# A change to a kernel

A Trainium2 kernel in raw Bass. Each change is traced through the code before it is run; then its result is given, and at the end why.

## The inputs

The reference program's inputs, by name, type and shape:

~~~text
x: float32 [8, 128, 512]
itok_B_0_7: int32 [8]
itok_B_0_2: int32 [8]
L0_cond_W: float32 [512, 512]
L0_cond_Wr: float32 [8, 512]
L0_cond_A: float32 [8, 16, 512]
L0_cond_B: float32 [8, 512, 16]
L0_attn_in_proj_w: float32 [18560, 512]
L0_attn_conv_w: float32 [10240, 1, 4]
L0_attn_conv_b: float32 [10240]
L0_attn_dt_bias: float32 [128]
L0_attn_A_log: float32 [128]
L0_attn_D: float32 [128]
L0_attn_norm_weight: float32 [8192]
L0_attn_out_proj_w: float32 [512, 8192]
L0_cond2_W: float32 [512, 512]
L0_cond2_lora_A: float32 [5, 512, 32]
L0_cond2_lora_B_w: float32 [512, 32]
L0_ffn_rmsnorm_weight: float32 [512]
L0_ffn_Wg: float32 [1376, 512]
L0_ffn_Wu: float32 [1376, 512]
L0_ffn_Wd: float32 [512, 1376]
~~~

## The kernel

This version passes the check below. Parts that the changes do not touch are left out, as marked.

~~~python
import concourse.bass as bass
from concourse import mybir
from contextlib import ExitStack
F32 = mybir.dt.float32
F32R = mybir.dt.float32r
BF16 = mybir.dt.bfloat16
I32 = mybir.dt.int32
ALU = mybir.AluOpType
ACT = mybir.ActivationFunctionType
AX = mybir.AxisListType
P = 128
NB, SEQ, DM = 8, 128, 512
TOK = NB * SEQ
HALF = TOK // 2
KT = DM // P
NH, HP = 128, 64
NG, NS = 8, 128
INTER = NH * HP
CT = INTER // P
GT = CT // NG
TAPS = 4
PAD = TAPS - 1
NCONV = 2 * NG + CT
NW = 1 + 2 * NG + 2 * CT
NE, RC = 8, 16
NL, RL = 5, 32
FF = 1376
FT = (FF + P - 1) // P
FP = FT * P
FR = FF - (FT - 1) * P
GU = 4 * (NG - 2)
DT = DM // P
CHUNKS = [(0, 512), (512, 512), (1024, FF - 1024)]
QMAX = 127.0
ROUND = 12582912.0
ROUTE_DIFF = 15
# ... lines 37 to 43 stand in the diff
def cut(start, size):
    return slice(start, start + size) if isinstance(start, int) else bass.ds(start, size)
def need(eng, sem, count):
    if isinstance(count, int) and count <= 0:
        return
    eng.wait_ge(sem, count)
def build(nc, x_tok, x_t, lang_ids, label_ids, cond_wt, cond_rt, cond_at, cond_bt, in_w, conv_w, conv_b,
          dt_bias, a_log, d_col, norm_col, out_wt, cond2_wt, lora_at, lora_bt, rms_w, w_gate_up, w_down, out):
    ctx = ExitStack()
    with ctx:
        place = [(nc.sbuf_base + 63) // 64 * 64]
        def room(nbytes):
            at = place[0]
            place[0] += (nbytes + 31) // 32 * 32
            assert place[0] <= nc.sbuf_usable_end, place[0]
            return at
        def sb(name, shape, dt, at=None):
            size = 2 if dt == BF16 else 4
            for n in shape[1:]:
                size *= n
            return nc.alloc_sbuf_tensor_at(name, shape, dt, offset=room(size) if at is None else at)
        def sem(name):
            return ctx.enter_context(nc.semaphore(name))
        ident = sb("ident", [P, P], F32)
        keep_ge = sb("keep_ge", [P, SEQ], F32)
        keep_gt = sb("keep_gt", [P, HALF], BF16)
# ... lines 70 to 74 left out
        dcol = sb("dcol", [P, CT], F32)
        ncol = sb("ncol", [P, CT], F32)
# ... lines 77 to 88 left out
        h_hi = sb("h_hi", [P, KT, TOK], F32R)
        h_lo = sb("h_lo", [P, KT, TOK], F32R)
        dts = sb("dts", [P, NB, NH], F32)
        rows = sb("rows", [3 * 2 * GT, TOK], BF16)
        rows_next = sb("rows_next", [3 * 2 * GT, TOK], BF16, at_gu)
        at_xg = room(4 * GT * TOK)
        xg = sb("xg", [P, GT, TOK], F32, at_xg)
        at_xh = place[0]
        xh = [sb(f"xh{i}", [P, GT // 2, P], F32R) for i in range(2)]
        xl = [sb(f"xl{i}", [P, GT // 2, P], F32R) for i in range(2)]
        at_wo = place[0]
        wo_hi = sb("wo_hi", [P, GT // 2, DM], F32R)
        wo_lo = sb("wo_lo", [P, GT // 2, DM], F32R)
        wo_raw = [sb(f"wo_raw{i}", [P, DM], F32) for i in range(2)]
        at_wraw = place[0]
        w_raw = [sb(f"w_raw{i}", [P, KT, P], F32) for i in range(2)]
        w_hi = [sb(f"w_hi{i}", [P, KT, P], F32R) for i in range(2)]
        w_lo = [sb(f"w_lo{i}", [P, KT, P], F32R) for i in range(2)]
        pre0 = sb("pre0", [P, NB, PAD + SEQ], F32)
        cv0 = sb("cv0", [P, TOK], F32)
        hs = [sb(f"hs{i}", [P, TOK], F32) for i in range(2)]
        at_gate = room(4 * TOK)
        gate = sb("gate", [P, TOK], F32, at_gate)
        X = sb("X", [P, NB, P], F32)
        at_lm = room(8 * TOK)
# ... lines 114 to 120 stand in the diff
        cv = [cv0, sb("cv1", [P, TOK], F32, at_gate)]
        xT = sb("xT", [P, KT, TOK], F32, at_xg)
        cwt = sb("cwt", [P, KT, DM], F32, at_xg + 4 * KT * TOK)
        cat_ = sb("cat", [P, KT, P], F32, at_xg + 4 * KT * (TOK + DM))
        cbt = sb("cbt", [P, DM], F32, at_xg + 4 * KT * (TOK + DM + P))
        crt = sb("crt", [P, KT, NE], F32, at_xg + 4 * KT * (TOK + DM + P) + 4 * DM)
        gexp = sb("gexp", [P, NB, NE, RC], F32, at_wo)
        gts = sb("gts", [P, TOK], F32, at_wo + 4 * TOK)
        Hg = sb("Hg", [P, TOK], F32, at_wo + 8 * TOK)
# ... lines 130 to 138 left out
        au, ex, lg, u = (sb(n, [P, TOK], F32, at_xg + 4 * TOK * i) for i, n in enumerate(["au", "ex", "lg", "u"]))
        one_e, back, inv, zero = (sb(n, [P, TOK], F32, at_xg + 4 * TOK * (4 + i))
                                  for i, n in enumerate(["one_e", "back", "inv", "zero"]))
        sp = sb("sp", [P, TOK], F32, at_lm)
        xa = sb("xa", [P, TOK], F32, at_lm + 4 * TOK)
        parts = sb("parts", [P, 3, TOK], BF16, at_wo)
        hpar = sb("hpar", [P, 4], F32, at_s + 4 * NB * 14)
        wd_raw = sb("wd_raw", [P, FP], F32, at_xg)
        wd_q = sb("wd_q", [P, FP], BF16, at_wo + 6 * TOK)
        wd_t = sb("wd_t", [P, FT, P], BF16, at_wo + 6 * TOK + 2 * FP)
# ... lines 149 to 161 left out
        rms_s = fb("rms_s", [P, DM], F32)
        c2wt = fb("c2wt", [P, KT, DM], F32)
        lat = fb("lat", [P, KT, NL * RL], F32)
        lbt = fb("lbt", [RL, DM], F32)
        assert at_f[0] <= main_from + 4 * (NG * TOK + 2 * KT * TOK)
        at_f[0] = at_wraw
# ... lines 168 to 170 left out
        low = fb("low", [P, RL], F32)
# ... lines 172 to 180 left out
        q2 = fb("q2", [P, FP], BF16)
        q2t = fb("q2t", [P, FT, P], BF16)
        of = fb("of", [P, DM], F32)
        assert at_f[0] <= nc.sbuf_usable_end
        gu_dram = nc.dram_tensor("gu_dram", [P, GU, KT, P], BF16).ap()
        wd_dram = nc.dram_tensor("wd_dram", [P, FT, DM], BF16).ap()
        ws_dram = nc.dram_tensor("ws_dram", [GU + DT, P], F32).ap()
        seg_rows = nc.dram_tensor("seg_rows", [3, NH, TOK], BF16).ap()
        psA = ctx.enter_context(nc.psum_tensor("psA", [P, TOK], F32))
        psB = ctx.enter_context(nc.psum_tensor("psB", [P, TOK], F32))
        psC = ctx.enter_context(nc.psum_tensor("psC", [P, TOK], F32))
# ... lines 192 to 198 stand in the diff
        wo_loaded = [sem("wo_loaded0"), sem("wo_loaded1")]
        rows_loaded, rows_kept, seg_stored = sem("rows_loaded"), sem("rows_kept"), sem("seg_stored")
        consts = sem("consts")
        dve_consts = sem("dve_consts")
        logits_done, route = sem("logits_done"), sem("route")
        route_exp, gexp_done = sem("route_exp"), sem("gexp_done")
        low_done, gt_done, gt_copied, hg_done = sem("low_done"), sem("gt_done"), sem("gt_copied"), sem("hg_done")
        h_done, h_hi_done, h_lo_done = sem("h_done"), sem("h_hi_done"), sem("h_lo_done")
        dt_done, dt_act, dt_dve, dtT_done, dts_done = (sem("dt_done"), sem("dt_act"), sem("dt_dve"), sem("dtT_done"),
# ... lines 208 to 213 left out
        xt_ready, x_done, gate_ready, gate_done = sem("xt_ready"), sem("x_done"), sem("gate_ready"), sem("gate_done")
        y_ready, y_done, xg_done, sq_steps = sem("y_ready"), sem("y_done"), sem("xg_done"), sem("sq_steps")
        ssq_ready, var_done, rms_done = sem("ssq_ready"), sem("var_done"), sem("rms_done")
        wo_scaled, wo_hi_done, wo_lo_done = sem("wo_scaled"), sem("wo_hi_done"), sem("wo_lo_done")
        xh_done, xl_done, o_ready, acc_done = sem("xh_done"), sem("xl_done"), sem("o_ready"), sem("acc_done")
        stored = sem("stored")
        wd_loaded, wd_steps, wdt_ready, wdt_done = (sem("wd_loaded"), sem("wd_steps"), sem("wdt_ready"),
                                                    sem("wdt_done"))
        turned_stored = sem("turned_stored")
# ... lines 223 to 229 stand in the diff
        norm_steps, q1t_ready, q1t_done = sem("norm_steps"), sem("q1t_ready"), sem("q1t_done")
        gu_ready, chunk_scaled, silu_done, prod_done = (sem("gu_ready"), sem("chunk_scaled"), sem("silu_done"),
                                                        sem("prod_done"))
        low_steps, h_steps, h_rounded, out_steps = sem("low_steps"), sem("h_steps"), sem("h_rounded"), sem("out_steps")
        q2t_ready, q2t_done, down_ready = sem("q2t_ready"), sem("q2t_done"), sem("down_ready")
        block = ctx.enter_context(nc.Block())
        @block.sync
        def _(sp_):
            def load_w(w, slot):
                need(sp_, w_lo_done, w - 1)
                sp_.dma_start(w_raw[slot][:], in_w[cut(w, 1)].rearrange("a p k c -> (a p) k c")).then_inc(w_loaded[slot], 16)
            def load_wo(v, slot):
                need(sp_, wo_lo_done, v - 1)
                sp_.dma_start(wo_raw[slot][:], out_wt[cut(v * P, P)]).then_inc(wo_loaded[slot], 16)
# ... lines 244 to 251 left out
            sp_.dma_start(idi[:], lang_ids.rearrange("(a n) -> a n", a=1).to_broadcast([P, NB])).then_inc(cond_loaded, 16)
# ... lines 253 to 255 left out
            sp_.dma_start(lab_i[:], label_ids.rearrange("(a n) -> a n", a=1).to_broadcast([P, NB])).then_inc(par_loaded, 16)
# ... lines 257 to 289 left out
            def group(g, first, last):
                for c in range(GT):
# ... lines 292 to 304 left out
                    if not first or c >= 3:
                        load_wo(n - 3, (c + 1) % 2)
# ... lines 307 to 310 left out
                        need(sp_, gut_done, i + 1)
                        sp_.dma_start(gu_dram[:, cut(i, 1), :, :].rearrange("p a k c -> p (a k) c"), gu_t[:]
                                      ).then_inc(turned_stored, 16)
                    if not last or 23 + 2 * n < NW:
                        load_w(23 + 2 * n, 1)
                if last:
                    sp_.wait_ge(gu_steps, WQ * GU)
                    sp_.dma_start(ws_dram.rearrange("t p -> p t"), ws[:], allow_slow_non_contiguous=True).then_inc(ws_stored, 16)
            group(0, True, False)
# ... lines 320 to 336 stand in the diff
            for k in range(KT):
                sp_.dma_start(guT[:, k, :].rearrange("p (t c) -> p t c", c=P), gu_dram[:, 0:2 * FT, k, :]
                              ).then_inc(ffn_loaded, 16)
            sp_.dma_start(wdT[:], wd_dram).then_inc(ffn_loaded, 16)
            with sp_.Fori(0, NB) as t:
                sp_.wait_ge(out_steps, 2 * t + 2)
                sp_.dma_start(out[cut(t, 1)].rearrange("b s d -> (b s) d"),
                              acc[:, cut(t, 1), :].rearrange("p a d -> p (a d)")).then_inc(stored, 16)
            sp_.wait_ge(stored, 16 * NB)
        @block.gpsimd
        def _(pool):
# ... lines 348 to 368 left out
            def out_low(v, i, high=wo_hi, low=wo_lo):
                need(pool, wo_hi_done, v + 1)
                nc.gpsimd.tensor_tensor(low[:, i, :], wo_raw[i % 2][:], high[:, i, :].bitcast(F32),
                                        ALU.subtract).then_inc(wo_lo_done, 1)
            def group(g, first, last):
                for c in range(GT + (1 if last else 0)):
# ... lines 375 to 377 left out
                    if not (first and c == 0):
                        tile, base = (c - 1) % GT, (2 * GT - 1) * (g if c else g - 1)
                        need(pool, xg_done, n)
# ... lines 381 to 388 left out
                    if c == GT:
                        pool.wait_ge(gate_ready, CT)
                        out_low(CT - 4, 0, wo_hi2, wo_lo2)
                        out_low(CT - 3, 1, wo_hi2, wo_lo2)
# ... lines 393 to 405 left out
            for i in range(2, 4):
                out_low(CT - 4 + i, i, wo_hi2, wo_lo2)
# ... lines 408 to 413 left out
        def _(act):
# ... lines 415 to 429 left out
            for half, ps in enumerate((psX, psO)):
                act.wait_ge(gt_done, half + 1)
                nc.scalar.activation(gts[:, half * HALF:(half + 1) * HALF], ps[:], ACT.Copy).then_inc(gt_copied, 1)
            for o, ps in enumerate((psB, psC, psA, psB)):
# ... lines 434 to 438 left out
            nc.scalar.activation(au[:], psA[:], ACT.Abs, bias=hpar[:, 0:1]).then_inc(dt_act, 1)
# ... lines 440 to 442 left out
            act.wait_ge(dve_consts, 2)
            nc.scalar.activation(lg[:], ex[:], ACT.Ln, bias=ones[:, 0:1]).then_inc(dt_act, 1)
            split_w(0, 1)
            def rounding(x, q, inv_, steps, first, rounded, at, part):
# ... lines 447 to 449 left out
                else:
                    need(act, rounded, at + 1)
# ... lines 452 to 478 left out
            def scan_ahead():
                keep_rows(0)
                conv_in(2 * NG, 0, psA, 2)
# ... lines 482 to 486 left out
            def out_scaled(v, slot):
                need(act, wo_loaded[slot], 8 * (v - slot) + 16)
                nc.scalar.activation(wo_raw[slot][:], wo_raw[slot][:], ACT.Copy, scale=ncol[:, cut(v, 1)]).then_inc(wo_scaled, 1)
            def out_high(v, slot, i, to=wo_hi):
                need(act, wo_scaled, v + 1)
                if to is wo_hi:
                    need(act, o_ready, 2 * (v - i))
                nc.scalar.activation(to[:, i, :], wo_raw[slot][:], ACT.Copy).then_inc(wo_hi_done, 1)
# ... lines 495 to 499 left out
            def xg_high(gp, half, t, close=False):
                need(act, xg_done, GT * gp + 4 + 4 * half)
                u_ = 2 * NB * gp + NB * half + t
                if t >= 2 or close:
                    need(act, o_ready, u_ - 1)
                nc.scalar.activation(xh[t % 2][:], xg[:, 4 * half:4 * half + 4, t * P:(t + 1) * P],
                                     ACT.Copy).then_inc(xh_done, 1)
            def group(g, first, last):
                for c in range(GT):
# ... lines 509 to 512 left out
                    if not tail:
                        conv_in(2 * NG + 1 + n, 0, psA, 1)
                        if not last or 20 + 2 * n < NW:
                            split_w(0, 10 + n)
                    if burst is not None:
                        xg_high(g - 1, burst, 0)
                        xg_high(g - 1, burst, 1)
# ... lines 520 to 525 left out
                    if burst is not None:
                        xg_high(g - 1, burst, 2)
                    if not tail:
                        q = 2 * NG + 1 + n
                        need(act, conv_taps, PAD * (q + 1))
                        need(act, xg_done, n)
                        nc.scalar.activation(hs[(c + 1) % 2][:], cv[0][:], ACT.Silu).then_inc(conv_done, 1)
                    if burst is not None:
                        xg_high(g - 1, burst, 3)
                    need(act, gate_ready, n + 1)
                    need(act, xg_done, n)
                    nc.scalar.activation(gate[:], psB[:], ACT.Silu).then_inc(gate_done, 1)
                    if not first or c >= 4:
                        out_scaled(n - 4, c % 2)
# ... lines 540 to 542 left out
                        gu_round(4 * (g - 1) + turn, 1)
                    if not last or 21 + 2 * n < NW:
                        split_w(1, 10 + n)
                    if burst is not None:
                        for t in range(4, NB):
                            xg_high(g - 1, burst, t)
                    if not first or c >= 4:
                        out_high(n - 4, c % 2, c % 4)
            group(0, True, False)
# ... lines 552 to 565 stand in the diff
                need(act, x1t_ready, t + 1)
                if not isinstance(t, int) or t:
                    need(act, x2_ready, t)
                nc.scalar.activation(x1t[:].rearrange("p k c -> p (k c)"), psX[:], ACT.Copy).then_inc(x1t_done, 1)
            def low_turned(t):
                need(act, lowt_ready, t + 1)
                nc.scalar.activation(lowt[:], psO[0:RL, 256:256 + P], ACT.Copy, scale=0.5).then_inc(lowt_done, 1)
            def mean_squared(t):
                need(act, x2_ready, t + 1)
                nc.scalar.activation(sqx[:], psC[:, 0:DM], ACT.Square, accum_out=fst[:, 0:1]).then_inc(ssqf_done, 1)
# ... lines 576 to 578 left out
            def ffn(t):
                adapt, norm = not isinstance(t, int) or t + 2 < NB, not isinstance(t, int) or t + 1 < NB
                if norm:
                    norm_round(t + 1)
                if adapt:
                    x_turned(t + 2)
                for i, (a, m) in enumerate(CHUNKS):
                    need(act, chunk_scaled, 6 * t + 2 * i + 1)
                    nc.scalar.activation(gs[:, a:a + m], gs[:, a:a + m], ACT.Silu).then_inc(silu_done, 1)
                if adapt and (not isinstance(t, int) or t + 3 < NB):
                    copy_x(t + 3)
                for part in range(2):
# ... lines 591 to 606 stand in the diff
                ffn(t)
            for t in range(NB - 3, NB):
                ffn(t)
        @block.vector
        def _(dve):
            V = nc.vector
            V.memset(ones[:], 1.0).then_inc(dve_consts, 1)
            for i in range(2):
                last = V.memset(pre[i][:, :, 0:PAD], 0.0)
            last.then_inc(dve_consts, 1)
            dve.wait_ge(consts, 7)
            V.tensor_tensor(pick[:], ident[0:48, 0:16], ident[0:48, 16:32], ALU.add).then_inc(dve_consts, 1)
            for b in range(HALF // SEQ):
                last = V.tensor_tensor(keep_gt[:, b * SEQ:(b + 1) * SEQ], keep_ge[:], ident[:], ALU.subtract)
            last.then_inc(dve_consts, 1)
            dve.wait_ge(dve_consts, 4)
            V.tensor_tensor(pick[:], pick[:], ident[0:48, 32:48], ALU.add).then_inc(dve_consts, 1)
            V.tensor_copy(ident_b[:], ident[:]).then_inc(dve_consts, 1)
# ... lines 625 to 630 left out
            wide = lambda a: a.unsqueeze(2).to_broadcast([P, NB, NE])
            over = lambda a: a.unsqueeze(1).to_broadcast([P, NB, NE])
# ... lines 633 to 636 left out
            step(V.scalar_tensor_tensor(S["logit"][:], S["eq"][:], 5.0,
                                        psX[:, 0:NB * NE].rearrange("p (b e) -> p b e", b=NB), ALU.mult, ALU.add))
# ... lines 639 to 648 left out
            assert count[0] == ROUTE_DIFF
# ... lines 650 to 658 left out
            V.tensor_copy(gexp[:].rearrange("p b e r -> p (b e) r"),
                          S["gate1"][:].rearrange("p b e -> p (b e)").unsqueeze(2).to_broadcast([P, NB * NE, RC])
                          ).then_inc(gexp_done, 1)
            dve.wait_ge(low_done, 1)
            for half in range(2):
                dve.wait_ge(gt_copied, half + 1)
                V.tensor_tensor(Hg[:, half * HALF:(half + 1) * HALF], psA[:, half * HALF:(half + 1) * HALF],
                                gts[:, half * HALF:(half + 1) * HALF], ALU.mult).then_inc(hg_done, 1)
            for o, ps in enumerate((psB, psC, psA, psB)):
# ... lines 668 to 714 left out
            V.tensor_scalar(u[:], psA[:], hpar[:, 0:1], 0.0, ALU.add, ALU.max).then_inc(dt_dve, 1)
# ... lines 716 to 728 left out
            def mask_g(g):
                need(dve, g_ready, g + 1)
                V.tensor_tensor(G[:, cut(g, 1), :, :].rearrange("p a b l -> p (a b) l"),
                                psC[:].rearrange("p (b l) -> p b l", b=NB),
                                keep_ge[:].unsqueeze(1).to_broadcast([P, NB, SEQ]), ALU.mult).then_inc(g_done, 1)
# ... lines 734 to 737 left out
            def dt_turned():
                for half, ps in enumerate((psX, psO)):
# ... lines 740 to 754 left out
            def wd_turned(m):
                for i, (ps, a, b) in enumerate(((psX, 0, 8), (psO, 8, FT))):
# ... lines 757 to 773 left out
            last.then_inc(dve_consts, 1)
# ... lines 775 to 780 left out
            def finish(m, tile):
                need(dve, y_ready, m + 1)
                V.scalar_tensor_tensor(hs[tile % 2][:], hs[tile % 2][:], dcol[:, cut(m, 1)], psC[:], ALU.mult,
                                       ALU.add).then_inc(y_done, 1)
                need(dve, y_done, m + 1)
                need(dve, gate_done, m + 1)
                V.tensor_tensor(xg[:, tile, :], hs[tile % 2][:], gate[:], ALU.mult).then_inc(xg_done, 1)
            def scan(n, k):
                need(dve, seg_ready, 4 * n + k + 1)
                need(dve, y_ready, n)
                V.tensor_tensor_scan(LM[:, k // 2, (k % 2) * HALF:(k % 2 + 1) * HALF], psX[:], keep_gt[:], 0.0,
                                     ALU.add, ALU.mult).then_inc(scan_done, 1)
            def xg_low(gp, half, t):
                u_ = 2 * NB * gp + NB * half + t
                need(dve, xh_done, u_ + 1)
                V.tensor_tensor(xl[t % 2][:], xg[:, 4 * half:4 * half + 4, t * P:(t + 1) * P],
                                xh[t % 2][:].bitcast(F32), ALU.subtract).then_inc(xl_done, 1)
            def add_out(gp, half, t, ps):
                u_ = 2 * NB * gp + NB * half + t
                need(dve, rms_done, gp + 1)
                need(dve, o_ready, u_ + 1)
                V.scalar_tensor_tensor(acc[:, t, :], ps, r_col[:, 2 * NB + t:2 * NB + t + 1], acc[:, t, :],
                                       ALU.mult, ALU.add).then_inc(acc_done, 1)
            def decay_times_g(n, c, k):
                need(dve, decay_done, 2 * n + k // 2 + 1)
                part = LM[:, k // 2, (k % 2) * HALF:(k % 2 + 1) * HALF]
# ... lines 807 to 810 left out
            def variance(gp):
                need(dve, ssq_ready, gp + 1)
                V.tensor_scalar(r_col[:, 0:NB], psO[:, 0:NB], 1.0 / (GT * P), 1e-5, ALU.mult, ALU.add).then_inc(var_done, 1)
            def drain_burst(gp, half):
                for t in range(NB):
                    add_out(gp, half, t, (psX, psO)[t % 2][:])
                    if t + 2 < NB:
                        xg_low(gp, half, t + 2)
            def group(g, first, last):
                for c in range(GT):
# ... lines 821 to 824 left out
                    if not (first and c == 0):
                        finish(n - 1, (c - 1) % GT)
# ... lines 827 to 832 left out
                    V.tensor_tensor(X[:].rearrange("p b (j c) -> p b j c", j=2),
                                    psC[:].rearrange("p (b j c) -> p b j c", b=NB, j=2),
                                    dts[:, :, cut(2 * n, 2)].unsqueeze(3).to_broadcast([P, NB, 2, HP]),
# ... lines 836 to 851 left out
                    if burst is not None:
                        xg_low(g - 1, burst, 0)
                        xg_low(g - 1, burst, 1)
# ... lines 855 to 865 left out
                    if not tail:
                        tap(q, 0, 1)
                        tap(q, 0, 0)
                    if burst == 0:
                        variance(g - 1)
                    if burst is not None:
                        drain_burst(g - 1, burst)
            group(0, True, False)
# ... lines 874 to 894 stand in the diff
                                label_sel[:, cut(t, 1), :].rearrange("p a l -> p (a l)").unsqueeze(2).to_broadcast([P, NL, RL]),
                                ALU.mult).then_inc(low_steps, 1)
                dve.wait_ge(low_steps, 2 * t + 1)
                V.tensor_reduce(low[:], lowm[:].rearrange("p a r -> p r a"), AX.X, ALU.add).then_inc(low_steps, 1)
            def mean_square(t):
                need(dve, ssqf_done, t + 1)
                V.tensor_scalar(fst[:, 1:2], fst[:, 0:1], 1.0 / DM, 1e-6, ALU.mult, ALU.add).then_inc(norm_steps, 1)
            def normed(t):
                need(dve, rmsf_done, t + 1)
                V.scalar_tensor_tensor(x3[:], psC[:, 0:DM], fst[:, 2:3], rms_s[:], ALU.mult, ALU.mult).then_inc(norm_steps, 1)
                scales(x3[:], (fst[:, 3:4], fst[:, 4:5]), fst[:, 5:6], xscale[:, cut(t, 1)], norm_steps,
                       NORM_STEPS * t + 2, after=True)
            def norm_turned(t):
                need(dve, q1t_ready, t + 1)
                clipped(q1t[:].rearrange("p k c -> p (k c)"), psX).then_inc(q1t_done, 1)
            def h_turned(t):
                for i, (ps, a, b) in enumerate(((psX, 0, 8), (psO, 8, FT))):
                    need(dve, q2t_ready, 2 * t + i + 1)
                    clipped(q2t[:, a:b, :].rearrange("p b c -> p (b c)"), ps).then_inc(q2t_done, 1)
            def finish_tile(t):
                need(dve, down_ready, t + 1)
                V.scalar_tensor_tensor(of[:], psC[:, DM:2 * DM], hscale[:, cut(t, 1)], wd_s[:], ALU.mult, ALU.mult
# ... lines 917 to 920 left out
            def ffn(t):
# ... lines 922 to 928 left out
                for i, (a, m) in enumerate(CHUNKS):
                    need(dve, gu_ready, 6 * t + 2 * i + 1)
                    lo = (i % 2) * HALF
                    V.scalar_tensor_tensor(gs[:, a:a + m], psA[:, lo:lo + m], xscale[:, cut(t, 1)], gu_s[:, a:a + m],
                                           ALU.mult, ALU.mult).then_inc(chunk_scaled, 1)
                    need(dve, gu_ready, 6 * t + 2 * i + 2)
                    V.scalar_tensor_tensor(us[:, a:a + m], psB[:, lo:lo + m], xscale[:, cut(t, 1)],
# ... lines 936 to 939 left out
                    need(dve, silu_done, 3 * t + i + 1)
                    need(dve, chunk_scaled, 6 * t + 2 * i + 2)
                    V.tensor_tensor(us[:, a:a + m], us[:, a:a + m], gs[:, a:a + m], ALU.mult).then_inc(prod_done, 1)
                need(dve, prod_done, 3 * t + 3)
                scales(us[:], (fst[:, 6:7], fst[:, 7:8]), fst[:, 8:9], hscale[:, cut(t, 1)], h_steps, H_STEPS * t)
                if norm:
                    norm_turned(t + 1)
                if adapt:
# ... lines 948 to 958 stand in the diff
            ffn(NB - 2)
            ffn(NB - 1)
            h_turned(NB - 1)
            finish_tile(NB - 1)
        @block.tensor
        def _(pe):
            M = nc.tensor.matmul
            def half_of(ps, half):
                return ps[:, half * HALF:(half + 1) * HALF]
            pe.wait_ge(crt_loaded, 16)
            for k in range(KT):
                pe.wait_ge(x_loaded[k], 16)
                for t in range(NB):
                    last = M(psX[:, t * NE:(t + 1) * NE], xT[:, k, t * P:(t + 1) * P], crt[:, k, :],
# ... lines 973 to 975 left out
            for half in range(2):
                for k in range(KT):
                    last = M(half_of(psA, half), cat_[:, k, :], half_of(xT[:, k, :], half), start=k == 0, stop=k == KT - 1)
            last.then_inc(low_done, 1)
            def base(o, ps):
                for half in range(2):
                    for k in range(KT):
                        M(half_of(ps, half), cwt[:, k, o * P:(o + 1) * P], half_of(xT[:, k, :], half), start=k == 0, stop=False)
            def lora(o, ps):
                for half in range(2):
                    pe.wait_ge(hg_done, half + 1)
                    last = M(half_of(ps, half), cbt[:, o * P:(o + 1) * P], half_of(Hg, half), start=False, stop=True)
                last.then_inc(h_done, 1)
            base(0, psB)
            base(1, psC)
            pe.wait_ge(consts, 7)
            pe.wait_ge(gexp_done, 1)
            for t in range(NB):
                ps = (psX, psO)[t // 4]
                last = M(ps[:, (t % 4) * P:(t % 4 + 1) * P], gexp[:, t].rearrange("p e r -> p (e r)"), ident[:],
# ... lines 996 to 998 left out
            lora(0, psB)
            lora(1, psC)
            base(2, psA)
            lora(2, psA)
            pe.wait_ge(h_lo_done, 1)
            base(3, psB)
            lora(3, psB)
            pe.wait_ge(h_lo_done, KT)
            def project(w, slot, ps, ready, between=None):
                need(pe, w_lo_done, w + 1)
                for half in range(2):
                    for k in range(KT):
                        M(half_of(ps, half), w_hi[slot][:, k, :], half_of(h_hi[:, k, :], half), start=k == 0, stop=False)
                        M(half_of(ps, half), w_hi[slot][:, k, :], half_of(h_lo[:, k, :], half), start=False, stop=False)
                        last = M(half_of(ps, half), w_lo[slot][:, k, :], half_of(h_hi[:, k, :], half), start=False,
# ... lines 1014 to 1017 left out
            project(0, 0, psA, dt_done)
            pe.wait_ge(dt_act, 2)
            pe.wait_ge(dt_dve, 1)
            def gram(g):
                need(pe, conv_done, 2 * g + 2)
                need(pe, g_done, g)
                for b in range(NB):
                    last = M(psC[:, b * SEQ:(b + 1) * SEQ], hs[0][:, b * SEQ:(b + 1) * SEQ], hs[1][:, b * SEQ:(b + 1) * SEQ],
# ... lines 1026 to 1036 left out
            def turn_wd(m):
                need(pe, wd_rounded, 2 * m + 2)
                need(pe, wdt_done, 2 * m)
                for i, (ps, a, b) in enumerate(((psX, 0, 8), (psO, 8, FT))):
# ... lines 1041 to 1047 left out
            pe.wait_ge(dve_consts, 6)
# ... lines 1049 to 1052 left out
            def turn_dt():
                pe.wait_ge(dt_dve, DT_SP)
                pe.wait_ge(wdt_done, 2 * DT)
                for b in range(NB):
                    ps = (psX, psO)[b // 4]
# ... lines 1058 to 1062 left out
            project(17, 1, psA, conv_ready)
            pe.wait_ge(dts_done, 2)
            pe.wait_ge(dve_consts, 5)
            def spread(g, c, k):
# ... lines 1067 to 1069 left out
                M(psX[:], pick[:, 2 * c + k // 2:2 * c + k // 2 + 1].to_broadcast([6 * GT, P]),
                  half_of(rows, k % 2), start=True, stop=True).then_inc(seg_ready, 1)
            def out_tiles(gp, half):
                need(pe, wo_lo_done, GT * gp + 4 * half + 4)
                for t in range(NB):
                    u_ = 2 * NB * gp + NB * half + t
                    need(pe, xl_done, u_ + 1)
                    if half == 0 and t == 1:
                        need(pe, var_done, gp + 1)
                    if t >= 2:
                        need(pe, acc_done, u_ - 1)
                    ps = (psX, psO)[t % 2]
                    for i in range(4):
                        M(ps[:], xh[t % 2][:, i, :], wo_hi[:, i, :], start=i == 0, stop=False)
# ... lines 1084 to 1110 stand in the diff
                    last = M(psO[:, t:t + 1], sqsum[:, t * P:(t + 1) * P], ones[:, 0:1], start=True, stop=True)
                last.then_inc(ssq_ready, 1)
            def group(g, first, last_):
                for c in range(GT):
                    n = GT * g + c
                    tail = last_ and c == GT - 1
                    burst = None if first else BURSTS.get(c)
                    if not first and c - 1 in BURSTS:
                        need(pe, acc_done, 2 * NB * (g - 1) + NB * (BURSTS[c - 1] + 1))
                    spread(g, c, 0)
                    if not tail:
                        need(pe, conv_evac, 2 * (2 * NG + 1 + n))
                        project(18 + 2 * n, 0, psA, conv_ready, lambda: spread(g, c, 1))
# ... lines 1124 to 1132 left out
                    for b in range(NB):
                        last = nc.tensor.transpose(psC[:, b * P:(b + 1) * P], hs[c % 2][:, b * P:(b + 1) * P], ident[:])
# ... lines 1135 to 1145 left out
                    need(pe, gate_done, n)
                    w = 18 + 2 * n if tail else 19 + 2 * n
                    project(w, 0 if tail else 1, psB, gate_ready)
                    if burst == 0:
                        sum_squares(g - 1)
# ... lines 1151 to 1153 left out
                    need(pe, x_done, n + 1)
                    for k in range(4):
                        need(pe, lm_done, 4 * n + k + 1)
                        j, half = k // 2, k % 2
                        for b in range(4 * half, 4 * half + 4):
                            last = M(psC[HP * j:HP * (j + 1), b * SEQ:(b + 1) * SEQ], X[:, b, HP * j:HP * (j + 1)],
                                     LM[:, j, b * SEQ:(b + 1) * SEQ], start=True, stop=True)
                    last.then_inc(y_ready, 1)
            group(0, True, False)
# ... lines 1163 to 1172 stand in the diff
                    need(pe, q1t_done, t - 1)
                for k in range(KT):
                    last = nc.tensor.transpose(psX[:, k * P:(k + 1) * P], x1s[:, k * P:(k + 1) * P], ident[:])
                last.then_inc(x1t_ready, 1)
            def adapt_base(t):
                need(pe, x1t_done, t + 1)
                if not isinstance(t, int) or t:
                    need(pe, norm_steps, NORM_STEPS * (t - 1) + 2)
                for k in range(KT):
                    M(psC[:, 0:DM], x1t[:, k, :], c2wt[:, k, :], start=k == 0, stop=False)
                if not isinstance(t, int) or t >= 3:
                    need(pe, q2t_done, 2 * (t - 2))
                for k in range(KT):
                    last = M(psO[:, 0:NL * RL], x1t[:, k, :], lat[:, k, :], start=k == 0, stop=k == KT - 1)
                last.then_inc(lowf_ready, 1)
            def adapt_low(t):
                need(pe, low_steps, 2 * t + 2)
                nc.tensor.transpose(psO[0:RL, 256:256 + P], low[:], ident[:]).then_inc(lowt_ready, 1)
                need(pe, lowt_done, t + 1)
                M(psC[:, 0:DM], lowt[:], lbt[:], start=False, stop=True).then_inc(x2_ready, 1)
            def turn_norm(t):
                need(pe, norm_rounded, 2 * t + 2)
                for k in range(KT):
                    last = nc.tensor.transpose(psX[:].bitcast(BF16)[:, k * P:(k + 1) * P], q1[:, k * P:(k + 1) * P], ident_b[:])
                last.then_inc(q1t_ready, 1)
            def gate_up(t):
                need(pe, q1t_done, t + 1)
                for i, (a, m) in enumerate(CHUNKS):
                    lo = (i % 2) * HALF
                    for j, (ps, col) in enumerate(((psA, a), (psB, FF + a))):
                        if i == 2 or i == 0 and (not isinstance(t, int) or t):
                            need(pe, chunk_scaled, 6 * t + (j - 1 if i == 0 else 1 + j))
                        for k in range(KT):
                            last = M(ps[:, lo:lo + m], q1t[:, k, :], guT[:, k, col:col + m], start=k == 0, stop=k == KT - 1)
                        last.then_inc(gu_ready, 1)
            def turn_h(t):
                need(pe, h_rounded, 2 * t + 2)
                for i, (ps, a, b) in enumerate(((psX, 0, 8), (psO, 8, FT))):
                    for k in range(a, b):
                        last = nc.tensor.transpose(ps[:].bitcast(BF16)[:, (k - a) * P:(k - a + 1) * P],
                                                   q2[:, k * P:(k + 1) * P], ident_b[:])
                    last.then_inc(q2t_ready, 1)
            def down_product(t):
                need(pe, q2t_done, 2 * t + 2)
                for k in range(FT):
                    rows_ = P if k < FT - 1 else FR
                    last = M(psC[:, DM:2 * DM], q2t[0:rows_, k, :], wdT[0:rows_, k, :], start=k == 0, stop=k == FT - 1)
                last.then_inc(down_ready, 1)
            def ffn(t):
# ... lines 1222 to 1228 left out
                if down_:
                    turn_h(t - 1)
                if adapt:
                    adapt_base(t + 2)
                if norm:
                    if down_:
                        need(pe, q2t_done, 2 * t - 1)
                    turn_norm(t + 1)
                if down_:
# ... lines 1238 to 1250 stand in the diff
            ffn(NB - 2)
            ffn(NB - 1)
            turn_h(NB - 1)
            down_product(NB - 1)
def kernel(**inputs):
    import numpy as np
    import concourse.bacc as bacc
    from concourse.bass_utils import run_bass_kernel_spmd
    a = {k: np.asarray(v) for k, v in inputs.items()}
    w_in = a["L0_attn_in_proj_w"].reshape(NW, P, KT, P).transpose(0, 3, 2, 1)
    gates, scans, bs, cs, dt = 0, CT, 2 * CT, 2 * CT + NG, NW - 1
    order = [dt] + [t + g for g in range(NG) for t in (bs, cs)] + [scans]
    for n in range(CT):
        order += ([scans + n + 1] if n + 1 < CT else []) + [gates + n]
    conv_order = [t - scans for t in order[1:2 * NG + 1]] + list(range(CT))
    conv_w = a["L0_attn_conv_w"].reshape(NCONV, P, TAPS)[conv_order].transpose(1, 0, 2)
    conv_b = a["L0_attn_conv_b"].reshape(NCONV, P)[conv_order].T
    arrays = {
        "x_tok": a["x"],
        "x_t": a["x"].reshape(TOK, DM).T,
# ... lines 1271 to 1281 left out
        "d_col": np.repeat(a["L0_attn_D"].reshape(CT, 2), HP, axis=1).T,
        "norm_col": a["L0_attn_norm_weight"].reshape(CT, P).T,
        "out_wt": a["L0_attn_out_proj_w"].T,
        "cond2_wt": a["L0_cond2_W"].T,
        "lora_at": a["L0_cond2_lora_A"].transpose(1, 0, 2).reshape(DM, NL * RL),
        "lora_bt": a["L0_cond2_lora_B_w"].T,
        "rms_w": a["L0_ffn_rmsnorm_weight"],
# ... lines 1289 to 1299 left out
~~~

## The check

Each version is built for the chip and then run in the instruction-level simulator with its race detector on. The run must end, and the outputs must be finite and agree with the reference within bounds. A version can fail by a data race, a semaphore race, a deadlock, NaN or inf, wrong values, a read of memory that it has not written, or a refusal by the build. The simulator fills memory that was never written with NaN and refuses most reads of bytes that still belong to an earlier tile. The race detector takes semaphore waits and drains, with what follows from them, as order. Queue order serves between TensorE's matmuls and transposes, except in the row-tile case below; on another engine it does not order a compute instruction's write after an earlier compute instruction's read, whatever the distance. It also counts as data races, when nothing orders them, two engines on one PSUM bank and 32-partition quadrant, reads included; two matmuls from different row tiles of one tiling mode into one bank and quadrant; and two Pool instructions in which different Q7 cores both read or both write the same 16 partitions, the cores being counted from each operand's start partition. A wait on an engine's compute instruction covers its earlier compute instructions. Most reads of SBUF or PSUM bytes last written under another tensor's name are refused, padding included.

## Change 1, to the kernel above

~~~diff
--- before.py
+++ after.py
@@ -37,7 +37,7 @@
 DT_SP, DT_PARTS = 9, 15
 COND_LOADS = 16 * 4
 NORM_STEPS, H_STEPS = 6, 4
-FFN_LOADS = 16 * 11
+ADAPTER_LOADS, FFN_LOADS = 16 * 4, 16 * 7
 WQ = 4
 BURSTS = {0: 0, 4: 1}
 DVE_TURN = (1, 2, 5, 6)
@@ -114,7 +114,8 @@
         LM = sb("LM", [P, 2, TOK], F32, at_lm)
         at_sq = room(8 * TOK)
         wo_hi2 = sb("wo_hi2", [P, GT // 2, DM], F32R, at_lm)
-        wo_lo2 = sb("wo_lo2", [P, GT // 2, DM], F32R, at_wraw)
+        wo_lo2 = sb("wo_lo2", [P, GT // 2, DM], F32R, at_gate)
+        assert at_lm == at_gate + 8 * TOK
         sq = sb("sq", [P, TOK], F32, at_sq)
         sqsum = sb("sqsum", [P, TOK], F32, at_sq + 4 * TOK)
         pre = [pre0, sb("pre1", [P, NB, PAD + SEQ], F32, at_sq)]
@@ -192,7 +193,11 @@
         psX = ctx.enter_context(nc.psum_tensor("psX", [P, HALF], F32))
         psO = ctx.enter_context(nc.psum_tensor("psO", [P, HALF], F32))
         conv_ps = [psA, psB]
-        tail_ps = [psX[:]] + [ps[:, half * HALF:(half + 1) * HALF] for ps in (psA, psB, psC) for half in range(2)]
+        cut_half = lambda k: slice(k * HALF, (k + 1) * HALF)
+        def tail_bank(half, t):
+            if half == 0:
+                return ([psX[:]] + [ps[:, cut_half(k)] for ps in (psA, psB, psC) for k in range(2)] + [psX[:]])[t], t // 7
+            return (psA, psB)[t % 4 // 2][:, cut_half(t % 2)], t + 2 if t < 4 else NB + t - 3
         crt_loaded, x_loaded = sem("crt_loaded"), [sem(f"x_loaded{k}") for k in range(KT)]
         cond_loaded, par_loaded, acc_loaded = sem("cond_loaded"), sem("par_loaded"), sem("acc_loaded")
         w_loaded = [sem("w_loaded0"), sem("w_loaded1")]
@@ -223,7 +228,7 @@
         gu_loaded, gu_steps, gut_ready, gut_done = (sem("gu_loaded"), sem("gu_steps"), sem("gut_ready"),
                                                     sem("gut_done"))
         wd_rounded, gu_rounded, norm_rounded = sem("wd_rounded"), sem("gu_rounded"), sem("norm_rounded")
-        ws_stored, ffn_loaded = sem("ws_stored"), sem("ffn_loaded")
+        ws_stored, adapter_loaded, ffn_loaded = sem("ws_stored"), sem("adapter_loaded"), sem("ffn_loaded")
         x1s_done, x1t_ready, x1t_done = sem("x1s_done"), sem("x1t_ready"), sem("x1t_done")
         lowf_ready, lowt_ready, lowt_done = sem("lowf_ready"), sem("lowt_ready"), sem("lowt_done")
         x2_ready, ssqf_done, rmsf_done = sem("x2_ready"), sem("ssqf_done"), sem("rmsf_done")
@@ -320,17 +325,18 @@
             with sp_.Fori(1, NG - 1) as g:
                 group(g, False, False)
             group(NG - 1, False, True)
-            for v in range(CT - 3, CT):
-                load_wo(v, v % 2)
+            load_wo(CT - 3, (CT - 3) % 2)
             sp_.wait_ge(lm_done, 4 * CT)
             sp_.wait_ge(gate_ready, CT)
+            spread_of = lambda a: a.rearrange("(a n) -> a n", a=1)
+            sp_.dma_start(c2wt[:], cond2_wt.rearrange("(k p) e -> p k e", p=P)).then_inc(adapter_loaded, 16)
+            sp_.dma_start(lat[:], lora_at.rearrange("(k p) e -> p k e", p=P)).then_inc(adapter_loaded, 16)
+            sp_.dma_start(lbt[:], lora_bt).then_inc(adapter_loaded, 16)
+            sp_.dma_start(rms_s[:], spread_of(rms_w).to_broadcast([P, DM])).then_inc(adapter_loaded, 16)
+            for v in range(CT - 2, CT):
+                load_wo(v, v % 2)
             sp_.wait_ge(turned_stored, 16 * (DT + GU))
             sp_.wait_ge(ws_stored, 16)
-            sp_.dma_start(c2wt[:], cond2_wt.rearrange("(k p) e -> p k e", p=P)).then_inc(ffn_loaded, 16)
-            sp_.dma_start(lat[:], lora_at.rearrange("(k p) e -> p k e", p=P)).then_inc(ffn_loaded, 16)
-            sp_.dma_start(lbt[:], lora_bt).then_inc(ffn_loaded, 16)
-            spread_of = lambda a: a.rearrange("(a n) -> a n", a=1)
-            sp_.dma_start(rms_s[:], spread_of(rms_w).to_broadcast([P, DM])).then_inc(ffn_loaded, 16)
             flat = ws_dram.rearrange("t p -> (t p)")
             sp_.dma_start(gu_s[:], spread_of(flat[0:2 * FP]).to_broadcast([P, 2 * FP])).then_inc(ffn_loaded, 16)
             sp_.dma_start(wd_s[:], spread_of(flat[GU * P:GU * P + DM]).to_broadcast([P, DM])).then_inc(ffn_loaded, 16)
@@ -552,14 +558,6 @@
             with act.Fori(1, NG - 1) as g:
                 group(g, False, False)
             group(NG - 1, False, True)
-            act.wait_ge(y_ready, CT)
-            for half in range(2):
-                for t in range(NB):
-                    xg_high(NG - 1, half, t, close=True)
-                    if half == 0 and 1 <= t < 5:
-                        out_scaled(CT - 5 + t, (t - 1) % 2)
-                    if half == 0 and 2 <= t < 6:
-                        out_high(CT - 6 + t, t % 2, t - 2, wo_hi2)
             def copy_x(t):
                 nc.scalar.activation(x1s[:], acc[:, cut(t, 1), :].rearrange("p a d -> p (a d)"), ACT.Copy).then_inc(x1s_done, 1)
             def x_turned(t):
@@ -591,16 +589,33 @@
                     rounding(us[:], q2[:, 0:FF], fst[:, 7:8], h_steps, H_STEPS * (t + 1), h_rounded, 2 * t, part)
                     if adapt:
                         (low_turned, mean_squared)[part](t + 2)
-            act.wait_ge(acc_done, 2 * NB * NG)
+            at = 2 * NB * (NG - 1)
+            act.wait_ge(y_ready, CT)
+            for t in range(NB):
+                xg_high(NG - 1, 0, t, close=True)
+                if 1 <= t < 5:
+                    out_scaled(CT - 5 + t, (t - 1) % 2)
+                if 2 <= t < 6:
+                    out_high(CT - 6 + t, t % 2, t - 2, wo_hi2)
+            for t in range(3):
+                xg_high(NG - 1, 1, t, close=True)
+            act.wait_ge(acc_done, at + NB + 1)
             copy_x(0)
+            xg_high(NG - 1, 1, 3, close=True)
             x_turned(0)
+            xg_high(NG - 1, 1, 4, close=True)
+            xg_high(NG - 1, 1, 5, close=True)
             low_turned(0)
             mean_squared(0)
+            act.wait_ge(acc_done, at + NB + 2)
             copy_x(1)
+            xg_high(NG - 1, 1, 6, close=True)
+            xg_high(NG - 1, 1, 7, close=True)
             x_turned(1)
             norm_round(0)
             low_turned(1)
             mean_squared(1)
+            act.wait_ge(acc_done, at + 2 * NB)
             copy_x(2)
             ffn(0)
             with act.Fori(1, NB - 3) as t:
@@ -874,21 +889,6 @@
             with dve.Fori(1, NG - 1) as g:
                 group(g, False, False)
             group(NG - 1, False, True)
-            xg_low(NG - 1, 0, 0)
-            xg_low(NG - 1, 0, 1)
-            finish(CT - 1, GT - 1)
-            for t in range(2, NB):
-                xg_low(NG - 1, 0, t)
-                if t == 6:
-                    variance(NG - 1)
-            for u_ in range(2 * NB):
-                add_out(NG - 1, u_ // NB, u_ % NB, tail_ps[u_ % len(tail_ps)])
-                if u_ < NB:
-                    xg_low(NG - 1, 1, u_)
-            dve.wait_ge(acc_done, 2 * NG * NB)
-            V.memset(q2[:], 0.0).then_inc(dve_consts, 1)
-            dve.wait_ge(dve_consts, 8)
-            dve.wait_ge(ffn_loaded, FFN_LOADS)
             def low_part(t):
                 need(dve, lowf_ready, t + 1)
                 V.tensor_tensor(lowm[:], psO[:, 0:NL * RL].rearrange("p (a r) -> p a r", a=NL),
@@ -948,11 +948,47 @@
                     low_part(t + 2)
                 if down_:
                     finish_tile(t - 1)
+            def tail_add(half, t):
+                add_out(NG - 1, half, t, tail_bank(half, t)[0])
+            xg_low(NG - 1, 0, 0)
+            xg_low(NG - 1, 0, 1)
+            finish(CT - 1, GT - 1)
+            for t in range(2, NB):
+                xg_low(NG - 1, 0, t)
+                if t == 6:
+                    variance(NG - 1)
+            tail_add(0, 0)
+            xg_low(NG - 1, 1, 0)
+            tail_add(0, 1)
+            xg_low(NG - 1, 1, 1)
+            tail_add(0, 2)
+            tail_add(0, 3)
+            xg_low(NG - 1, 1, 2)
+            for t in range(4, NB):
+                tail_add(0, t)
+            tail_add(1, 0)
+            xg_low(NG - 1, 1, 3)
+            tail_add(1, 1)
+            xg_low(NG - 1, 1, 4)
+            xg_low(NG - 1, 1, 5)
+            dve.wait_ge(adapter_loaded, ADAPTER_LOADS)
             low_part(0)
+            tail_add(1, 2)
+            xg_low(NG - 1, 1, 6)
+            tail_add(1, 3)
+            xg_low(NG - 1, 1, 7)
             mean_square(0)
             normed(0)
+            tail_add(1, 4)
+            tail_add(1, 5)
             low_part(1)
+            tail_add(1, 6)
+            tail_add(1, 7)
             norm_turned(0)
+            dve.wait_ge(acc_done, 2 * NG * NB)
+            V.memset(q2[:], 0.0).then_inc(dve_consts, 1)
+            dve.wait_ge(dve_consts, 8)
+            dve.wait_ge(ffn_loaded, FFN_LOADS)
             ffn(0)
             with dve.Fori(1, NB - 2) as t:
                 ffn(t)
@@ -1084,27 +1120,27 @@
                         M(ps[:], xh[t % 2][:, i, :], wo_lo[:, i, :], start=False, stop=False)
                         last = M(ps[:], xl[t % 2][:, i, :], wo_hi[:, i, :], start=False, stop=i == 3)
                     last.then_inc(o_ready, 1)
-            def last_tiles(half):
-                need(pe, wo_lo_done, GT * (NG - 1) + 4 * half + 4)
-                for t in range(NB):
-                    u_ = 2 * NB * (NG - 1) + NB * half + t
-                    if half == 0 and t == 0:
-                        need(pe, acc_done, u_)
-                    if half == 0 and t == 3:
-                        need(pe, gate_done, CT)
-                    if half == 0 and t == 5:
-                        need(pe, xg_done, CT)
-                        sum_squares(NG - 1)
-                    need(pe, xl_done, u_ + 1)
-                    if NB * half + t >= len(tail_ps):
-                        need(pe, acc_done, u_ + 1 - len(tail_ps))
-                    ps = tail_ps[(NB * half + t) % len(tail_ps)]
-                    high, low = ((wo_hi, wo_lo), (wo_hi2, wo_lo2))[half]
-                    for i in range(4):
-                        M(ps, xh[t % 2][:, i, :], high[:, i, :], start=i == 0, stop=False)
-                        M(ps, xh[t % 2][:, i, :], low[:, i, :], start=False, stop=False)
-                        last = M(ps, xl[t % 2][:, i, :], high[:, i, :], start=False, stop=i == 3)
-                    last.then_inc(o_ready, 1)
+            def last_tile(half, t):
+                at = 2 * NB * (NG - 1)
+                if t == 0:
+                    need(pe, wo_lo_done, GT * (NG - 1) + 4 * half + 4)
+                if half == 0 and t == 0:
+                    need(pe, acc_done, at)
+                if half == 0 and t == 3:
+                    need(pe, gate_done, CT)
+                if half == 0 and t == 5:
+                    need(pe, xg_done, CT)
+                    sum_squares(NG - 1)
+                need(pe, xl_done, at + NB * half + t + 1)
+                ps, added = tail_bank(half, t)
+                if added:
+                    need(pe, acc_done, at + added)
+                high, low = ((wo_hi, wo_lo), (wo_hi2, wo_lo2))[half]
+                for i in range(4):
+                    M(ps, xh[t % 2][:, i, :], high[:, i, :], start=i == 0, stop=False)
+                    M(ps, xh[t % 2][:, i, :], low[:, i, :], start=False, stop=False)
+                    last = M(ps, xl[t % 2][:, i, :], high[:, i, :], start=False, stop=i == 3)
+                last.then_inc(o_ready, 1)
             def sum_squares(gp):
                 need(pe, sq_steps, (2 * GT - 1) * (gp + 1))
                 for t in range(NB):
@@ -1163,10 +1199,6 @@
             with pe.Fori(1, NG - 1) as g:
                 group(g, False, False)
             group(NG - 1, False, True)
-            for half in range(2):
-                last_tiles(half)
-            pe.wait_ge(acc_done, 2 * NB * NG)
-            pe.wait_ge(ffn_loaded, FFN_LOADS)
             def turn_x(t):
                 need(pe, x1s_done, t + 1)
                 if not isinstance(t, int) or t >= 2:
@@ -1238,13 +1270,26 @@
                     down_product(t - 1)
                 if adapt:
                     adapt_low(t + 2)
+            for t in range(NB):
+                last_tile(0, t)
+            for t in range(3):
+                last_tile(1, t)
+            pe.wait_ge(acc_done, 2 * NB * (NG - 1) + NB)
             turn_x(0)
+            last_tile(1, 3)
+            pe.wait_ge(adapter_loaded, ADAPTER_LOADS)
             adapt_base(0)
+            last_tile(1, 4)
             adapt_low(0)
+            last_tile(1, 5)
             turn_x(1)
+            last_tile(1, 6)
             adapt_base(1)
+            last_tile(1, 7)
             turn_norm(0)
             adapt_low(1)
+            pe.wait_ge(acc_done, 2 * NB * NG)
+            pe.wait_ge(ffn_loaded, FFN_LOADS)
             ffn(0)
             with pe.Fori(1, NB - 2) as t:
                 ffn(t)
~~~

### Trace

1. The hunks in order.
   - Constants: `FFN_LOADS` splits into `ADAPTER_LOADS` = 64 and `FFN_LOADS` = 112.
   - SBUF: `wo_lo2` moves from `at_wraw` to `at_gate`, with an assert.
   - PSUM: `tail_ps` becomes `tail_bank(half, t)`, over psX, psA, psB, psC.
   - Semaphore `adapter_loaded` is new.
   - SP: the four adapter loads move ahead of `load_wo(62)` and `load_wo(63)`, and ahead of the waits on `turned_stored` and `ws_stored`.
   - ACT: the tail is interleaved with `copy_x`, `x_turned`, `low_turned`, `mean_squared`.
   - DVE: the tail is interleaved with `low_part`, `mean_square`, `normed`; the q2 memset and the `ffn_loaded` wait come later.
   - PE: `last_tiles` becomes `last_tile`, interleaved with `turn_x`, `adapt_base`, `adapt_low`, `turn_norm`.

2. Sizes. CT = 64 and GT = 8. `wo_lo2` is 4*512*4 = 8192 bytes. `gate` is 4096 and `X` is 8*128*4 = 4096, so `at_lm == at_gate + 8*TOK` holds and LM (`wo_hi2`) is untouched.

3. Does Pool overwrite `gate` or `X` while they are in use? `out_low(60, 0, wo_hi2, wo_lo2)` runs at c == GT, after `need(pool, xg_done, n)`. The line that sets n is left out for Pool; PE's n = GT*g + c gives 64. `xg_done` 64 is raised by the multiply that reads `gate`, and that multiply waited for `gate_done` 64. `X` is last read by the matmuls that raise `y_ready` 64. `finish(63)` waits for that count, and so does ACT before `out_high(60)`, whose `wo_hi_done` 61 Pool awaits. The `X` bytes are therefore covered even without the unseen line. Closed.

4. Do the early FFN buffers touch `wo_lo2`? From `at_wraw` to `at_gate` there are 12288 (w_raw, w_hi, w_lo) + 4192 + 4096 + 8192 = 28768 bytes. x1s, x1t, lowm, low, lowt, sqx, x3, q1, q1t come to about 11.5 KB if their shapes follow their uses, and gs and us add 11008. q2, q2t and `of` are declared last. The tail writes the first set, and the total before q2 is near 22.5 KB. The declarations are partly left out, but the margin is about 6 KB. q2 and later buffers are written only after `acc_done` 128. The old `wo_lo2` at `at_wraw` would have met x1s, and the move removes that.

5. Adapter loads. The arena ends within `main_from + 65536`. Summed from the uses, rms_s starts near 47104 and c2wt, lat, lbt follow, over the end of h_hi and h_lo if those end the region. SP waits first for `lm_done` 256 and `gate_ready` 64, after which no `project` remains. Lines 149-161 are left out. The dropped `turned_stored` and `ws_stored` waits guard DRAM scratch and staging; the DRAM reads `gu_s`, `wd_s`, `guT`, `wdT` still come after them. Four loads give 64 and seven give 1 + 1 + 4 + 1 = 7, or 112. Both waits take the full total, as the Trainium skill's DMA page requires, since an intermediate count does not say which bytes landed.

6. Can SP's new order stall? `load_wo(61)` needs `wo_lo_done` 60, which the group gives. `load_wo(62)` needs 61, from Pool after ACT's `out_high(60)` at t = 2. `load_wo(63)` needs 62, after t = 3. ACT needs them at t = 3 and t = 4. The `lm_done` and `gate_ready` waits depend on none of these weights. No cycle.

7. Banks, with at = 112. Half 0 uses psX, A0, A1, B0, B1, C0, C1, psX; t = 7 waits at+1, the add of t = 0. Half 1: t = 0..3 use A0, A1, B0, B1, last held by half 0 t = 1..4, and wait at+2..at+5. t = 4..7 reuse them and wait at+9..at+12, exactly the adds of half 1 t = 0..3. First use: B0 after `gate_done` 64, C0 after `xg_done` 64.

8. Same-engine accumulation in `acc`. `add_out(1, 0)` reads what `add_out(0, 0)` wrote. It waits `o_ready` at+9, whose tile waited `acc_done` at+2. For t = 1, 2, 3 the tiles waited at+3, at+4, at+5, again one past the needed add. For t = 4..7, at+9 and above cover half 0. Each pair is ordered by semaphores.

9. psX, psO, psC for the adapter. PE waits at+8 before `turn_x(0)`, so psX (half 0, t = 7) and C0 (t = 5) are read. psO was read by `variance`, and `add_out` waits for `rms_done`, which follows `var_done`; at+8 covers it. `turn_x(1)` overwrites psX after `adapt_base(0)` took `x1t_done` 1. `turn_norm(0)` writes psX after `adapt_base(1)` took `x1t_done` 2. `adapt_base(1)` waits `norm_steps` 2, which is `normed(0)`'s read of psC, and `adapt_low(0)` had taken `lowt_done` 1 for psO.

10. Does `last_tile(1, 4)` break the open psC group? It writes psA, and the Trainium skill's PSUM page says `first_mm` clears bits only in the bank and quadrants written. psC keeps its bits until `adapt_low(0)` with start=False. Closed.

11. Deadlock, first half. DVE does add(0,0), low(1,0), add(0,1), low(1,1). xh(1,0) needs `o_ready` at+7, tile (0,6), with no acc wait. xh(1,1) needs at+8, tile (0,7), which needs acc at+1: done. low(1,2) needs xh(1,2), `o_ready` at+9, tile (1,0), which needs xl(1,0) and acc at+2: done. Adds to (0,7) and add(1,0) follow, at+9.

12. Deadlock, middle. ACT takes at+9, copies tile 0, then xh(1,3) needs `o_ready` at+10; tile (1,1) has acc at+3. DVE low(1,3), add(1,1). `x_turned(0)` needs `turn_x(0)`, issued after tile (1,2), whose xl and at+4 exist. xh(1,4) needs tile (1,2); xh(1,5) needs tile (1,3), whose xl and at+5 exist. DVE reaches `low_part(0)`, which needs `adapt_base(0)`, next on PE. Tile (1,4) has xl and at+9. `adapt_low(0)` has `low_steps` 2, and ACT's `low_turned(0)` follows xh(1,5), so it is reachable.

13. Deadlock, last. ACT takes at+10, `copy_x(1)` (x1s was read by `turn_x(0)`, as `x1t_ready` 1 showed), xh(1,6) from tile (1,4), xh(1,7) from tile (1,5), which needs at+10: done. DVE add(1,2) and low(1,6), add(1,3) and low(1,7) match. Tile (1,6) needs at+11; `adapt_base(1)` needs `x1t_done` 2, after xh(1,7), and `norm_steps` 2, from DVE before add(1,4). `rmsf_done` is raised in left-out code, not in the printed ACT tail; if it is Pool's, it follows `out_low(63)`, already free. Tile (1,7) needs at+12: done. `norm_turned(0)` needs `norm_round(0)` and `turn_norm(0)`; both come after things already met. `adapt_low(1)` has `low_steps` 4 before `norm_turned(0)`. All end.

14. Reuse of xh and xl: with close=True ACT waits `o_ready` u_-1, the tile two back, and DVE inherits it through `xh_done`. `copy_x(t)` reads `acc` tile t after at+8+t+1. `copy_x(2)` waits 128. fst[:, 0:1] is rewritten by `mean_squared(1)` after `x2_ready` 2, behind `norm_steps` 2. The q2 memset still precedes `ffn(0)`'s steps that let ACT write q2. PE enters `gate_up(0)` on psA and psB after `acc_done` 128.

15. Weighing. Every printed dependency closes. The riskiest new access is Pool's write of `wo_lo2` over `gate`, closed by `need(pool, xg_done, n)`; the residual risk is unseen arena and Pool lines. The forecast is that the check passes.

Verdict before the run: it passes the check (chance of passing: 88 in 100).

### Result

The version passed the check.

## Why change 1 passed

A near version deadlocked:

~~~text
DeadlockException: Deadlock detected!
simulate(): machine quiescent with 8 timeline(s) still parked — deadlock:
  Core 0: ACT waits for DVE, DVE waits for ACT.
  The program has branches, so an instruction said to be still to come may never run.
  Core 0: ACT is stuck at I-2453 (Activation, kernel.py:562): acc_done (Sem162) is 118 and must be >= 121. DVE I-4657 (TensorScalarPtr, kernel.py:817) would add 1, but comes 2 instructions after I-4654, where DVE is stuck; 9 more instructions would add to it.
[cut]
~~~

From that version to this one:

~~~diff
--- before.py
+++ after.py
@@ -962,10 +962,13 @@
             tail_add(0, 1)
             xg_low(NG - 1, 1, 1)
-            for t in range(1, 4):
-                tail_add(0, 2 * t)
-                tail_add(0, 2 * t + 1)
-                xg_low(NG - 1, 1, t + 1)
+            tail_add(0, 2)
+            tail_add(0, 3)
+            xg_low(NG - 1, 1, 2)
+            for t in range(4, NB):
+                tail_add(0, t)
             tail_add(1, 0)
+            xg_low(NG - 1, 1, 3)
             tail_add(1, 1)
+            xg_low(NG - 1, 1, 4)
             xg_low(NG - 1, 1, 5)
             dve.wait_ge(adapter_loaded, ADAPTER_LOADS)
~~~

The tight place is a handshake between ACT and DVE. ACT runs `act.wait_ge(acc_done, at + NB + 1)` before `copy_x(0)` and issues `xg_high(NG - 1, 1, 3, close=True)` only after it. With `at` = 112 the wait is for 121: eight adds of half 0 and one of half 1. So DVE must reach `tail_add(1, 0)` without needing `xh_done` of (1, 3).

Here `for t in range(4, NB): tail_add(0, t)` and `tail_add(1, 0)` stand before `xg_low(NG - 1, 1, 3)`, so the count reaches 121 first.

In the near version the loop `for t in range(1, 4)` put the subtract of (1, 3) after `tail_add(0, 5)`. Six adds had then run: 112 + 6 = 118, as the message prints. DVE was likely stuck in that subtract (I-4654), with `tail_add(0, 6)` next (I-4657) and 9 adds behind it. ACT held `xg_high` of (1, 3) behind 121.

The rule comes from the code and the message: each engine issues in program order, so a wait cannot be met by an instruction queued behind one that needs what the waiter issues only after that wait. The later 122 wait is met by `tail_add(1, 1)`, ahead of `xg_low(NG - 1, 1, 6)`.

On a chip. No chip run of this version is shown, and a pass in the simulator leaves that open.

The trace in hindsight. The forecast was right. Step 11 decided it: "Adds to (0,7) and add(1,0) follow, at+9" comes before low(1,3), which step 12 places after ACT takes at+9. 

Step 15 called the Pool write of `wo_lo2` over `gate` the riskiest access. The near version's run shows that the ACT/DVE order was at least as delicate, and steps 11 to 13 had closed it.

Steps 3, 4, 5 and 13 rested partly on left-out lines: Pool's n, the buffer shapes, the placement of the adapter tensors, and who raises `rmsf_done`. The pass settles these doubts for the simulator only.

To carry over. When a tail is interleaved across in-order engines and one waits for a running count before producing the next operand, count the increments the other engine has issued before its first instruction that needs that operand.
